# A change to a kernel

A Trainium2 kernel in Tile. Each change is traced through the code before it is run; then its result is given, and at the end why.

## The inputs

From the reference program:

~~~python
kernel_name = 'mk_conv_seq_d2_conv_nchw128_68a323'
~~~

The reference program's inputs, by name, type and shape:

~~~text
x: float32 [4, 128, 128, 128]
L0_conv_ln1_g: float32 [128]
L0_conv_ln1_b: float32 [128]
L0_conv_w_qkv: float32 [128, 384]
L0_conv_w_out: float32 [128, 128]
L0_conv_b_out: float32 [128]
L0_conv_ln2_g: float32 [128]
L0_conv_ln2_b: float32 [128]
L0_conv_w_p0: float32 [128, 256]
L0_conv_b_p0: float32 [256]
L0_conv_dw_k: float32 [256, 1, 5, 5]
L0_conv_bn_g: float32 [256]
L0_conv_bn_b: float32 [256]
L0_conv_w_p2: float32 [256, 128]
L0_conv_b_p2: float32 [128]
L1_conv_w1: float32 [128, 128, 3, 3]
L1_conv_w2: float32 [128, 128, 3, 3]
L1_conv_gamma1: float32 [128]
L1_conv_beta1: float32 [128]
L1_conv_gamma2: float32 [128]
L1_conv_beta2: float32 [128]
~~~

## The kernel

This version passes the check below. Parts that the changes do not touch are left out, as marked.

~~~python
from contextlib import ExitStack, nullcontext
import concourse.bass as bass
import concourse.tile as tile
from concourse import bass_isa, mybir
from concourse.masks import make_identity
from concourse._compat import with_exitstack
F32 = mybir.dt.float32
F8 = mybir.dt.float8e4
AF = mybir.ActivationFunctionType
ALU = mybir.AluOpType
AX = mybir.AxisListType
P = 128
HEADS = 4
HD = P // HEADS
RS = 16
STEP = RS - 2
NR = (P - RS) // STEP + 1
NT = RS * RS
RB = 4
LB = 8
NBLK = P // RB
NU2 = NBLK // 2
QW = P + 2
LN_EPS = 1e-5
BN_EPS = 1e-5
ROUND = 12582912.0
N_TAPS = 25
MAX_SCORE = 64.0
GR = 16
CW = P // 2
KD = 2 * (GR + 4)
NCK = 8
MANUAL = {mybir.EngineType.PE, mybir.EngineType.Activation, mybir.EngineType.DVE, mybir.EngineType.SP}
def row_chunks(start, stop, n=RB):
    return [(r, min(n, stop - r)) for r in range(start, stop, n)]
# ... lines 36 to 63 left out
):
    nc = tc.nc
    B = x.shape[0]
    PSUM = bass.MemoryType.PSUM
    tag = "s" if safe else "f"
    const = ctx.enter_context(tc.tile_pool(name=f"const_{tag}", bufs=1))
    dram = ctx.enter_context(
        tc.tile_pool(name=f"dram_{tag}", bufs=1, space=bass.MemoryType.DRAM)
    )
    xf_d = [dram.tile([P, P * P], F32, name=f"xf_d{b}") for b in range(B)]
    y2_d = [dram.tile([P + 4, 2, 2 * P, CW], F32, name=f"y2_d{b}") for b in range(B)]
    cv_d = [dram.tile([P // GR, 2 * P, GR * P], F32, name=f"cv_d{b}") for b in range(B)]
    dw_d = dram.tile([2 * NCK, KD, 3, 16 * 32], F32, name="dw_d")
    pad_d = dram.tile([2 * GR + 3, 7, 2 * P], F32, name="pad_d")
    band_d = dram.tile([32, 3, KD, 2 * P], F32, name="band_d")
    c1_d = [dram.tile([P, P * P], F32, name=f"c1_d{b}") for b in range(B - 1)]
    id_d = [dram.tile([P, P * P], F32, name=f"id_d{b}") for b in range(B)]
    def vector(v, name):
        n = v.shape[0] // P
        t = const.tile([P, n], F32, name=name)
        nc.sync.dma_start(out=t, in_=v.rearrange("(h p) -> p h", p=P))
        return t
    nc.scalar.preload_act_table_set("natural_log_exp_and_others")
    ident = const.tile([P, P], F32, name="ident")
    make_identity(nc, ident)
    ones = const.tile([P, HD], F32, name="ones")
    nc.vector.memset(ones, 1.0)
    eps_t = const.tile([P, 1], F32, name="eps_t")
    nc.vector.memset(eps_t, LN_EPS)
    mhalf = const.tile([P, 2], F32, name="mhalf")
    nc.vector.memset(mhalf, -0.5)
    wqkv = const.tile([P, 3 * P], F32, name="wqkv")
    nc.sync.dma_start(out=wqkv, in_=w_qkv)
    g1, b1 = vector(ln1_g, "g1"), vector(ln1_b, "b1")
    wo = const.tile([P, P], F32, name="wo")
# ... lines 99 to 101 left out
    wp0 = const.tile([P, 2, P], F32, name="wp0")
    nc.sync.dma_start(out=wp0, in_=w_p0.rearrange("p (h m) -> p h m", h=2))
    bp0 = vector(b_p0, "bp0")
    with (
        tc.tile_pool(name=f"prep_{tag}", bufs=1) as prep,
        tc.tile_pool(name=f"ps_p_{tag}", bufs=1, space=PSUM) as ps_p,
    ):
        center = prep.tile([P, P], F32, name="center")
        nc.vector.tensor_scalar(center, ident, -1.0 / P, None, ALU.add)
        nc.vector.tensor_scalar(wqkv[:, :P], wqkv[:, :P], float(HD) ** -0.5, None, ALU.mult)
        pb = ps_p.tile([P, 8], F32, name="pb")
        qb = const.tile([P, 1], F32, name="qb")
        nc.tensor.matmul(pb[:, 0:1], wqkv[:, :P], b1, start=True, stop=True)
        nc.vector.tensor_copy(qb, pb[:, 0:1])
        bv = prep.tile([P, 1], F32, name="bv")
# ... lines 117 to 120 left out
        for h in range(2):
            nc.tensor.matmul(pb[:, 3 + h : 4 + h], wp0[:, h, :], b2, start=True, stop=True)
        nc.vector.tensor_tensor(bp0, pb[:, 3:5], bp0, ALU.add)
        nc.vector.tensor_scalar(wqkv, wqkv, g1, None, ALU.mult)
        nc.vector.tensor_scalar(wp0, wp0, g2, None, ALU.mult)
        for w in (wqkv, wp0.rearrange("p h m -> p (h m)")):
            n = w.shape[1]
            pw = ps_p.tile([P, 3 * P], F32, name="pw")
            nc.tensor.matmul(pw[:, :n], center, w, start=True, stop=True)
            nc.vector.tensor_copy(w, pw[:, :n])
    quad = const.tile([P, HEADS], F32, name="quad")
    nc.vector.tensor_reduce(quad, ident.rearrange("p (q d) -> p q d", d=32), AX.X, ALU.add)
    bands = [(b, i) for b in range(B) for i in range(NR)]
    units = [(b, 0, P // GR) for b in range(B - 1)] + [(B - 1, g, n) for g, n in ((0, 4), (4, 2), (6, 2))]
    sctx = ctx.enter_context(ExitStack())
    st0 = sctx.enter_context(tc.tile_pool(name=f"st0_{tag}", bufs=1)).tile(
        [P, NCK, 2, 4, len(units), 6], F32, name="st0"
    )
    with ExitStack() as actx:
        pool = lambda name, bufs, **k: actx.enter_context(
            tc.tile_pool(name=f"{name}_{tag}", bufs=bufs, **k)
        )
        rp, op = pool("rp", 2), pool("op", 2)
        y2p, up, cp = pool("y2p", 1), pool("up", 3), pool("cp", 2)
        work, dev, xnp, xfp = pool("work", 1), pool("dev", 2), pool("xnp", 3), pool("xfp", 2)
        rowp = pool("rowp", 4, space=bass.MemoryType.DRAM)
        small = pool("small", 6)
        ps_s, ps_o, ps_m = (pool(n, k, space=PSUM) for n, k in (("ps_s", 1), ("ps_o", 1), ("ps_m", 3)))
        bctx = actx.enter_context(ExitStack())
        pool = lambda name, bufs: bctx.enter_context(tc.tile_pool(name=f"{name}_{tag}", bufs=bufs))
        xp, yp, sums = pool("xp", 2), pool("yp", 2), pool("sums", 1)
        att, attn_t, attn_v = pool("att", 2 if safe else 4), pool("attn_t", 2), pool("attn_v", 2)
        y2t = [[y2p.tile([P, RB, 2, CW], F32, name=f"y2_{h}{n}") for n in range(2)] for h in range(2)]
        stores = []
        xb, xr, yr, qs, kr, ob = {}, {}, {}, {}, {}, {}
        def scratch(n):
            return up.tile([P, 32 * CW], F32, name="u")[:, :n]
        def band_matrices():
            held = {}
            def zeros():
                zero = scratch(2 * 2 * 2 * CW)
                nc.gpsimd.memset(zero, 0.0)
                held["taps"] = taps = scratch(2 * P)[:N_TAPS]
                nc.sync.dma_start(out=taps, in_=dw_k.rearrange("c o i j -> (o i j) c"))
                n = (2 * GR + 3) * 7 * 2 * P // P
                nc.sync.dma_start(
                    out=pad_d.rearrange("y x c -> (y x c)").rearrange("(p n) -> p n", p=P),
                    in_=zero[:, :n],
                )
                held["zero"] = zero
            def edges(b):
                for d in (y2_d[b][0:2], y2_d[b][P + 2 :]):
                    nc.sync.dma_start(
                        out=d.rearrange("r e c x -> (r e c x)").rearrange("(p n) -> p n", p=P),
                        in_=held["zero"],
                    )
            def padded_taps():
                for dy in range(5):
                    nc.sync.dma_start(
                        out=pad_d[GR - 1 + dy, 1:6, :], in_=held["taps"][5 * dy : 5 * dy + 5, :]
                    )
            def by_outputs(ro):
                for eo in range(2):
                    nc.sync.dma_start(
                        out=band_d[2 * ro + eo].rearrange("s (r e) c -> s r (e c)", e=2),
                        in_=bass.AP(
                            pad_d.tensor,
                            pad_d[GR - 1 - ro, 1 - eo, 0:1].offset,
                            [[4 * P, 3], [7 * 2 * P, GR + 4], [1, 4 * P]],
                        ),
                    )
            def load(c, s):
                by_m = scratch(32 * 64)[:KD].rearrange("p (m c) -> p m c", m=32)
                nc.sync.dma_start(
                    out=by_m, in_=band_d[:, s, :, c : c + 64].rearrange("m p c -> p m c")
                )
                held[c, s] = by_m
            def turn(c, s, half):
                if half == 0:
                    held["c"] = scratch(32 * 64)[:KD]
# ... lines 201 to 211 left out
            def several(*steps):
                def run_all():
                    for s in steps:
                        s()
                return run_all
# ... lines 217 to 227 left out
        def quantised(n, w):
            q = const.tile([P, 9, P], F8, name=f"wq{n}")
            ks = const.tile([P, 1], F32, name=f"kscale{n}")
            wq.append(q)
            kscale.append(ks)
            held = {}
            def load():
                held["w"] = scratch(9 * P)
                nc.sync.dma_start(out=held["w"], in_=w)
            def largest():
                am = small.tile([P, 1], F32, name="am", bufs=2)
                nc.vector.tensor_reduce(am, held["w"], AX.X, ALU.max, apply_absolute_value=True)
                held["row"] = row = rowp.tile([4, 256], F32, name="row")
                store(row[0:1, :P].rearrange("a p -> p a"), am)
            def spread():
                row = held["row"]
                held["am"] = dev.tile([P, 256], F32, name="rstd")[:, :P]
                nc.sync.dma_start(out=held["am"], in_=bass.AP(row.tensor, row.offset, [[0, P], [1, P]]))
            def scales():
                alpha = held["alpha"] = small.tile([P, 1], F32, name="alpha", bufs=2)
                nc.vector.tensor_reduce(alpha, held["am"], AX.X, ALU.max)
                nc.vector.tensor_scalar(alpha, alpha, 1e-12, None, ALU.add)
                nc.vector.tensor_scalar(ks, alpha, 1.0 / 105.0, None, ALU.mult)
                held["ra"] = small.tile([P, 1], F32, name="ra", bufs=2)
                nc.vector.reciprocal(held["ra"], alpha)
            def clip():
                nc.vector.tensor_scalar(held["w"], held["w"], held["ra"], 1.0, ALU.mult, ALU.min)
            def widen():
                nc.vector.tensor_scalar(held["w"], held["w"], -1.0, 7.0, ALU.max, ALU.mult)
            def to_int():
                nc.vector.tensor_scalar(held["w"], held["w"], ROUND, None, ALU.add)
            def to_f8():
                nc.vector.tensor_scalar(
                    q.rearrange("p t o -> p (t o)"), held["w"], ROUND, None, ALU.subtract, saturate=False
                )
            def clip_all():
                scales()
                clip()
            return [load, largest, spread, clip_all, widen, to_int, to_f8]
        def normalise(src, n):
            held = {}
            w = n // 4
            def squares():
                held["sq"] = sq = work.tile([P, LB * P], F32, name="sq")
                nc.scalar.activation(sq[:, :n], src(), AF.Square)
            def variance():
                ps = ps_m.tile([P, 2, 256], F32, name="pm")
# ... lines 275 to 280 left out
                held["rstd"] = rstd = dev.tile([P, 256], F32, name="rstd")
# ... lines 282 to 287 left out
            def deviation():
                rstd = held.pop("rstd")[:, :w]
                nc.scalar.activation(rstd, rstd, AF.Ln, bias=eps_t)
                nc.scalar.activation(rstd, rstd, AF.Exp, scale=-0.5)
                held["row"] = row = rowp.tile([4, 256], F32, name="row")
                nc.scalar.dma_start(out=row[:, :w], in_=rstd[0:P:32, :])
            def spread():
                row = held.pop("row")
                held["xn"] = xn = xnp.tile([P, LB * P], F32, name="xn")
                nc.sync.dma_start(
                    out=xn[:, :n].rearrange("p (q w) -> p q w", q=4),
                    in_=bass.AP(row.tensor, row.offset, [[0, P], [256, 4], [1, w]]),
                )
            def scaled():
                xn = held.pop("xn")
                halves = [xn[:, hh * n // 2 : (hh + 1) * n // 2] for hh in range(2)]
                for hh, t in enumerate(halves):
                    nc.vector.tensor_tensor(t, t, src()[:, hh * n // 2 : (hh + 1) * n // 2], ALU.mult)
                return halves
            return squares, variance, deviation, spread, scaled
        def store(out, in_):
            stores.append((out, in_))
        def flush(n, engine=nc.sync):
            for out, in_ in stores[:n]:
                engine.dma_start(out=out, in_=in_)
            del stores[:n]
        def rows_of(t, r, n):
            return t[:, r : r + n, :].rearrange("p r c -> p (r c)")
        def windows(a, n):
            a = a[:, : n * P]
            return bass.AP(a.tensor, a.offset, [a.ap[0], [STEP, NR], [P, n], [1, RS]])
        def load_rows(pool, name, t, r, n):
            b, i = bands[t]
            xt = pool.tile([P, LB * P], F32, name=name)
            nc.sync.dma_start(
                out=xt[:, : n * P].rearrange("p (r c) -> p r c", c=P),
                in_=x[b, :, i * STEP + r : i * STEP + r + n, :],
            )
            return xt
        def row_blocks(t):
            return row_chunks(0 if bands[t][1] == 0 else 2, RS, LB)
        def load_ahead(t, n):
            if t + 1 < len(bands):
                nxt = row_blocks(t + 1)[n]
                xb[t + 1, nxt[0]] = load_rows(xp, "xt", t + 1, *nxt)
        def ln1_begin(t):
            b, i = bands[t]
            qs[t] = yp.tile([P, RS, P], F32, name="q")
            if i:
                nc.gpsimd.tensor_copy(rows_of(qs[t], 0, 2), rows_of(qs[t - 1], RS - 2, 2))
            for held, name in ((yr, "yr"), (kr, "kr")):
                held[t] = yp.tile([P, NR, RS, RS], F32, name=name)
                if i:
                    nc.gpsimd.tensor_copy(
                        held[t][:, :, 0:2, :], held[t - 1][:, :, RS - 2 :, :]
                    )
        def ln1_chunks(t):
            chunks = []
            for at, (r, n) in enumerate(row_blocks(t)):
                held = {}
                squares, variance, deviation, spread, scaled = normalise(lambda r=r, n=n: xb[t, r][:, : n * P], n * P)
                def second(r=r, n=n, at=at, held=held, scaled=scaled):
                    held["xn"] = scaled()
                    load_ahead(t, at)
                    for hh in range(2):
                        nc.gpsimd.tensor_copy(
                            yr[t][:, :, r + hh * n // 2 : r + (hh + 1) * n // 2, :],
                            windows(held["xn"][hh], n // 2),
                        )
                def project(m, hh, r=r, n=n // 2, held=held):
                    r = r + hh * n
                    pm = ps_m.tile([P, 512], F32, name="pm")
# ... lines 360 to 374 left out
        def post_begin(t):
            b, i = bands[t]
            rows = RS if i == NR - 1 else STEP
            o = ob[t]
            if i:
                nc.gpsimd.tensor_tensor(o[:, 0:2, :], o[:, 0:2, :], ob[t - 1][:, RS - 2 :, :], ALU.add)
                nc.gpsimd.tensor_scalar(o[:, 0:2, :], o[:, 0:2, :], 0.5, 1.0, ALU.mult, ALU.mult)
            seam = o[:, :rows, STEP : STEP * NR].rearrange("p r (j c) -> p r j c", c=STEP)[:, :, :, 0:2]
            nc.gpsimd.tensor_scalar(seam, seam, 0.5, 1.0, ALU.mult, ALU.mult)
        def finished(t):
            return row_chunks(0, RS if bands[t][1] == NR - 1 else STEP, LB)
        def fetch(t, n):
            xr[t, n] = load_rows(rp, "xr", t, *finished(t)[n])
        def post_chunks(t):
            b, i = bands[t]
            chunks = []
            for at, (r, n) in enumerate(finished(t)):
# ... lines 392 to 395 left out
                def project(hh, r=r, n=n, at=at, held=held):
                    if hh == 0:
                        held["xf"] = xfp.tile([P, LB * P], F32, name="xf")
                    px = slice(hh * n // 2 * P, (hh + 1) * n // 2 * P)
                    pm = ps_m.tile([P, 512], F32, name="pm")
# ... lines 401 to 410 left out
                def second(held=held, scaled=scaled):
                    held["xn"] = scaled()
                def p0(h, hh, r=r, n=n // 2, held=held):
                    row = i * STEP + r + hh * n
                    pm = ps_m.tile([P, 512], F32, name="pm")
# ... lines 416 to 420 left out
                    nc.scalar.activation(
                        y[:, :n],
                        pm[:, : n * P].rearrange("p (r c e) -> p r e c", r=n, e=2),
                        AF.Identity, bias=bp0[:, h : h + 1],
                    )
                    store(
                        y2_d[b][row + 2 : row + n + 2, :, h * P : (h + 1) * P, :].rearrange(
                            "r e p x -> p (r e) x"
                        ),
# ... lines 430 to 435 left out
            return chunks
        def weights(wt, k, jj, n, dma):
            for half in range(2):
                dma(
                    out=wt[64 * half : 64 * half + KD].rearrange("p s c m -> p s (c m)"),
                    in_=dw_d[2 * k + half, :, :, 256 * jj : 256 * (jj + n)],
                )
        def conv_steps(n, ahead=2, rest=None):
            b, g0, ng = units[n]
            nc_ = min(8, 32 // ng)
            tiles = [(k, jj, c) for k in range(NCK) for jj in range(2) for c in range(0, 8, nc_)]
            steps, U, W = [], {}, {}
            nj = nc_ // 4
            def load(at):
                k, jj, c = tiles[at]
                if rest:
                    W[k, jj] = rest[0][k][:, :, 8 * jj : 8 * jj + 8, :]
                    ut = rest[1].tile([P, ng * nc_ * CW], F32, name="u")
                else:
                    if c == 0:
                        W[k, jj] = up.tile([P, 3, 8, 32], F32, name="w")
                        weights(W[k, jj], k, jj, 1, nc.sync.dma_start)
                    ut = up.tile([P, 32 * CW], F32, name="u")[:, : ng * nc_ * CW]
                U[at] = ut = ut.rearrange("p (g c x) -> p g c x", g=ng, c=nc_)
                for half in range(2):
                    ch = 32 * k + 16 * half + 8 * jj + c
                    for a, z in ((0, GR), (GR, GR + 4)):
                        nc.sync.dma_start(
                            out=ut[64 * half + 2 * a : 64 * half + 2 * z].rearrange(
                                "p g c x -> p g (c x)"
                            ),
                            in_=bass.AP(
                                y2_d[b].tensor,
                                y2_d[b][GR * g0 + a, 0, ch, 0:1].offset,
                                [[2 * P * CW, 2 * (z - a)], [GR * 2 * 2 * P * CW, ng], [1, nc_ * CW]],
                            ),
                        )
            def products(at):
                k, jj, c0 = tiles[at]
                ut, wt = U.pop(at), W[k, jj]
                if rest:
                    sc = ps_s.tile([P, 2, 2, NT], F32, name=f"sc{at % 2}")
                    pc = [
                        sc[:, half].rearrange("p a n -> p (a n)")[:, : nj * ng * CW].rearrange(
                            "p (j g x) -> p j g x", j=nj, g=ng
                        )
                        for half in range(2)
                    ]
                else:
                    pc = [ps_m.tile([P, nj, ng, CW], F32, name="pm") for _ in range(2)]
                for j in range(nj):
                    for s, (a, z) in ((1, (0, CW)), (0, (1, CW)), (2, (0, CW - 1))):
                        for half in range(2):
                            hs = slice(64 * half, 64 * half + KD)
                            for q in range(4):
                                c = 4 * j + q
                                nc.tensor.matmul(
                                    pc[half][32 * q : 32 * q + 32, j, :, a:z],
                                    wt[hs, s, c0 + c, :], ut[hs, :, c, a + s - 1 : z + s - 1],
                                    start=(s == 1), stop=(s == 2),
                                )
                for half in range(2):
                    cv = (rest[1] if rest else cp).tile([P, nj, ng, CW], F32, name=f"c{half}")
                    nc.scalar.copy(
                        cv.rearrange("p j g x -> p (j g x)"), pc[half].rearrange("p j g x -> p (j g x)")
                    )
                    for j in range(nj):
                        nc.vector.bn_stats(
                            st0[:, k, half, 2 * jj + c0 // 4 + j, n, :], cv[:, j].rearrange("p g x -> p (g x)")
                        )
                        ch = 32 * k + 16 * half + 8 * jj + c0 + 4 * j
                        store(
                            bass.AP(
                                cv_d[b].tensor,
                                cv_d[b][g0, ch, 0:1].offset,
                                [[CW, P], [2 * P * GR * P, ng], [1, CW]],
                            ),
                            cv[:, j],
                        )
            def begin():
                for at in range(ahead):
                    load(at)
            steps.append(begin)
            for at in range(len(tiles)):
                def one(at=at):
                    if at + ahead < len(tiles):
                        load(at + ahead)
                    products(at)
                steps.append(one)
            return steps
        def attention(t):
            b, i = bands[t]
            S = {}
            def begin():
                ob[t] = op.tile([P, RS, P], F32, name="ob")
            def queries(j, hs, r=0, n=RS):
                return qs[t][hs, r : r + n, j * STEP : j * STEP + RS]
            def region(src, j):
                return src[t][:, j].rearrange("p r c -> p (r c)")
            def values_in(j):
                two = range(j, min(j + 2, NR))
                pv = ps_m.tile([P, 2, 2, P], F32, name="pm")
                for m in range(len(two)):
                    for c in range(2):
                        nc.tensor.matmul(
                            pv[:, m, c, :], region(yr, j + m)[:, c * P : (c + 1) * P], wqkv[:, 2 * P :],
                            start=True, stop=True,
                        )
                v = attn_v.tile([P, 2, 2, P], F32, name="v")
                nc.scalar.copy(v[:, : len(two)], pv[:, : len(two)])
                for m in range(len(two)):
                    S["v", j + m] = v[:, m]
            def scores(j):
                sc = [ps_s.tile([P, 2, 2, NT], F32, name=f"sc{p}") for p in range(2)]
# ... lines 550 to 558 left out
                for p in range(2):
                    pt = att.tile([P, 2, 2, NT], F32, name="pt")
                    nc.scalar.activation(pt, sc[p], AF.Exp)
                    S["pt", j].append(pt)
            def halves(j):
                S["sm", j] = []
                for p in range(2):
                    sm = sums.tile([P, 2, NT], F32, name=f"sm{p}")
                    pt = S["pt", j][p]
                    add = nc.vector.tensor_tensor if p else nc.gpsimd.tensor_tensor
                    add(sm, pt[:, :, 0, :], pt[:, :, 1, :], ALU.add)
                    S["sm", j].append(sm)
            def scores_safe(j):
                S["pt", j] = [att.tile([P, 2, 2, NT], F32, name="pt") for p in range(2)]
                qt = attn_t.tile([P, NT], F32, name="rd")
# ... lines 574 to 576 left out
                for h in range(HEADS):
                    hs = slice(h * HD, (h + 1) * HD)
                    sc = ps_s.tile([P, 2, 2, NT], F32, name=f"sc{h % 2}")
# ... lines 580 to 585 left out
                    nmax = small.tile([P, 2], F32, name="nmax")
                    nc.vector.tensor_reduce(nmax, sc[:, 0], AX.X, ALU.max, negate=True)
                    pr = attn_t.tile([P, 2, NT], F32, name="pr")
                    den = small.tile([P, 2], F32, name="den")
# ... lines 590 to 605 left out
            def values(j):
                pt, v = S.pop(("pt", j)), S.pop(("v", j))
                po = ps_o.tile([P, 2, NT], F32, name="po")
                for kc in range(2):
                    for h in range(HEADS):
                        hs = slice(h * HD, (h + 1) * HD)
                        nc.tensor.matmul(
                            po[hs, 0, :], v[:, kc, hs], pt[h // 2][:, h % 2, kc, :],
                            start=(kc == 0), stop=(kc == 1),
                        )
                if not safe:
                    sm = S.pop(("sm", j))
                    for h in range(HEADS):
                        hs = slice(h * HD, (h + 1) * HD)
                        nc.tensor.matmul(
                            po[hs, 1, :], ones, sm[h // 2][:, h % 2, :], start=True, stop=True
                        )
                o, po_ = ob[t], po[:, 0, :].rearrange("p (r c) -> p r c", c=RS)
                new = o[:, :, j * STEP + 2 if j else 0 : j * STEP + RS]
                part = attn_t.tile([P, RS, 2], F32, name="part")
                if safe:
                    nc.vector.tensor_copy(new, po_[:, :, 2 if j else 0 :])
                    if j:
                        nc.vector.tensor_copy(part, po_[:, :, 0:2])
                else:
                    rd = sums.tile([P, NT], F32, name="rd")
                    nc.vector.reciprocal(rd, po[:, 1, :])
                    rd_ = rd.rearrange("p (r c) -> p r c", c=RS)
                    nc.vector.tensor_tensor(new, po_[:, :, 2 if j else 0 :], rd_[:, :, 2 if j else 0 :], ALU.mult)
                    if j:
                        nc.vector.tensor_tensor(part, po_[:, :, 0:2], rd_[:, :, 0:2], ALU.mult)
                if j:
                    seam = o[:, :, j * STEP : j * STEP + 2]
                    nc.gpsimd.tensor_tensor(seam, seam, part, ALU.add)
# ... lines 640 to 643 left out
        def beside(t):
            one = list(early) if t else ln1_chunks(1)
            early[:] = ln1_chunks(t + 2) if t + 2 < T else []
            two = post_chunks(t - 1) if t else []
            had = len(todo)
            if t >= 2:
                b, i = bands[t - 2]
                if i == NR - 1 and b < B - 1:
                    todo.extend(conv_steps(b))
                    share[0] = NR if b < B - 2 else 5
                elif b == B - 1 and i == 4:
                    todo.extend(conv_steps(B - 1))
                    share[0] = 2
                elif b == B - 1 and i == 6:
                    todo.extend(conv_steps(B))
                    share[0] = 1
            fresh = len(todo) > had
            n = len(todo) // share[0] if fresh else -(-len(todo) // max(share[0], 1))
            conv = [todo.pop(0) for _ in range(n)]
            share[0] -= 1
            a1, a2 = one if one else ([None] * 9,) * 2
            b1, b2 = two if two else ([None] * 11,) * 2
            if t == T:
                return [
                    *conv, *left, *b1[:2], *b2[:2], b1[2], b1[3], b2[2], b2[3], b1[4], b2[4], b1[5], b2[5],
                    b1[6], *b1[7:], b2[6], *b2[7:],
                ]
            c = [[] for _ in range(NR)]
            d = [[] for _ in range(NR)]
            twice = len(conv) > NR
            for j in sorted((1, 3, 5, 7, 8, 4, 6, 2, 0)[: len(conv)]):
                c[j] = [conv.pop(0)]
                d[j] = [conv.pop(0)] if twice and j and conv else []
            x1 = lambda: fetch(t, 0)
            x2 = lambda: fetch(t, 1)
            f, left[:] = list(left), b2[7:]
            s1 = early[0][0] if early else None
            plan = [
                ([a1[1]], [], f, [*c[0], a1[2]]),
                ([], [a1[3], *c[1]], [], [a2[0]]),
                ([a2[1]], [a1[4]], b1[:2], [*c[2], a2[2]]),
                ([], [a2[3], *c[3]], [], [b1[2]]),
                ([b1[3]], [a2[4]], [*a1[5:], *b2[:2]], [*c[4], b1[4]]),
                ([], [b1[5], *c[5]], [], [b2[2]]),
                ([b2[3]], [b1[6]], a2[5:], [*c[6], b2[4]]),
                ([], [b2[5], x1, *c[7]], [], []),
                ([], [b2[6], x2], b1[7:], [*c[8], s1]),
            ]
            if t == 0:
                plan[0] = ([], [], [], [*c[0], *a1[:3]])
            if t <= NR:
                left[:] = [*b1[9:], *b2[7:]]
                full = (f[:3], f[3:], b1[:2], a1[5:7], a1[7:], b2[:2], a2[5:7], a2[7:], b1[7:9])
                plan = [(one, two, w, four) for (one, two, three, four), w in zip(plan, full)]
            return [(one, two, three, four + d[j]) for j, (one, two, three, four) in enumerate(plan)]
        def run(steps):
            for s in steps:
                if s:
                    n = len(stores)
                    s()
                    flush(n)
        T = len(bands)
        todo, share, left, early = [], [0], [], []
        wq, kscale, tail = [], [], []
        one, two = quantised(0, w1), quantised(1, w2)
        for n in range(len(one) + 1):
            todo += one[n : n + 1] + two[max(n - 1, 0) : n]
        todo += band_matrices()
        share[0] = NR + 1
        for blk in row_blocks(0):
            xb[0, blk[0]] = load_rows(xp, "xt", 0, *blk)
        bng, bnb = vector(bn_g, "bng"), vector(bn_b, "bnb")
        wp2 = const.tile([P, 2, P], F32, name="wp2")
        nc.sync.dma_start(out=wp2, in_=w_p2.rearrange("(h p) m -> p h m", p=P))
        bp2 = vector(b_p2, "bp2")
        ga1, be1 = vector(gamma1, "ga1"), vector(beta1, "be1")
        ga2, be2 = vector(gamma2, "ga2"), vector(beta2, "be2")
        with nullcontext() if safe else tc.manual_schedule(engines=MANUAL):
            ln1_begin(0)
            for steps in zip(*ln1_chunks(0)):
                run(steps)
            last = None
            for t in range(T):
                flush(len(stores))
                scores, halves, values_in, values = attention(t)
                if t + 1 < T:
                    ln1_begin(t + 1)
                for j, side in enumerate(beside(t)):
                    scores(j)
                    if last:
                        last()
                    run(side[0])
                    halves(j)
                    if j == 0 and t:
                        post_begin(t - 1)
                    run(side[1])
                    if j % 2 == 0:
                        values_in(j)
                    run(side[2])
                    run(side[3])
                    last = lambda j=j, values=values: values(j)
            last()
            post_begin(T - 1)
            flush(len(stores))
            bctx.close()
            tail += [actx.enter_context(tc.tile_pool(name=f"late{n}_{tag}", bufs=n)) for n in (1, 4)]
            all_w = [tail[0].tile([P, 3, 16, 32], F32, name=f"w{k}") for k in range(NCK)]
            for k in range(NCK // 2):
                weights(all_w[k], k, 0, 2, nc.sync.dma_start)
            run(beside(T))
            flush(len(stores))
            run(todo)
            for n, s in enumerate(conv_steps(len(units) - 1, 4, (all_w, tail[1]))):
                s()
                flush(len(stores), nc.scalar)
                if n < NCK // 2:
                    weights(all_w[NCK // 2 + n], NCK // 2 + n, 0, 2, nc.sync.dma_start)
            flush(len(stores))
    def affine(mean, var, n, gamma, beta, name):
        rs = const.tile([P, n], F32, name=f"rs{name}")
        nc.vector.tensor_scalar(rs, var, BN_EPS, None, ALU.add)
        nc.gpsimd.tensor_tensor(rs, rs, mhalf[:, :n], ALU.pow)
        scale = const.tile([P, n], F32, name=f"scale{name}")
        nc.vector.tensor_tensor(scale, rs, gamma, ALU.mult)
        shift = const.tile([P, n], F32, name=f"shift{name}")
        nc.vector.tensor_tensor(shift, mean, scale, ALU.mult)
        nc.vector.tensor_tensor(shift, beta, shift, ALU.subtract)
        return scale, shift
    def batchnorm(st, gamma, beta, ks, times, name):
        mv = const.tile([P, 2], F32, name=f"mv{name}")
        ks2 = const.tile([P, 1], F32, name=f"ks2{name}")
        gk = const.tile([P, 2], F32, name=f"gk{name}")
        bt = const.tile([P, 1], F32, name=f"bt{name}")
        at = B * NBLK - 8
        def before():
            nc.vector.tensor_tensor(ks2, ks, ks, ALU.mult)
            for n, sign in enumerate((1.0, -1.0)):
                nc.vector.tensor_scalar(gk[:, n : n + 1], gamma, ks, sign * times, ALU.mult, ALU.mult)
            nc.vector.tensor_scalar(bt, beta, times, None, ALU.mult)
        def most():
            nc.vector.bn_aggr(mv, st[:, :at, :].rearrange("p c s -> p (c s)"))
            half = at * RB * P / 2.0
            for n in range(2):
                e = st[:, at - 1, 3 * n : 3 * n + 3]
                nc.vector.memset(e[:, 0:1], half)
                nc.vector.tensor_copy(e[:, 1:2], mv[:, 0:1])
                nc.vector.tensor_scalar(e[:, 2:3], mv[:, 1:2], half, None, ALU.mult)
        def rest():
            nc.vector.bn_aggr(mv, st[:, at - 1 :, :].rearrange("p c s -> p (c s)"))
            rs = const.tile([P, 1], F32, name=f"rs{name}")
            nc.vector.tensor_scalar(rs, mv[:, 1:2], ks2, BN_EPS, ALU.mult, ALU.add)
            nc.gpsimd.tensor_tensor(rs, rs, mhalf[:, :1], ALU.pow)
            scale = const.tile([P, 2], F32, name=f"scale{name}")
            nc.vector.tensor_scalar(scale, gk, rs, None, ALU.mult)
            shift = const.tile([P, 1], F32, name=f"shift{name}")
            nc.vector.scalar_tensor_tensor(
                shift, mv[:, 0:1], scale[:, 1:2], bt, ALU.mult, ALU.add
            )
            return scale[:, 0:1], shift
        return before, most, rest
    mv0 = const.tile([P, 2, 2], F32, name="mv0")
    with (
        tc.tile_pool(name=f"bn0_{tag}", bufs=1) as bn0,
        tc.tile_pool(name=f"ps_q_{tag}", bufs=1, space=PSUM) as ps_q,
    ):
        nk = NCK * 2 * 4
        mv = bn0.tile([P, 2, nk], F32, name="mvp")
# ... lines 811 to 813 left out
        sq = bn0.tile([P, nk], F32, name="sqp")
        nc.vector.tensor_tensor(sq, mv[:, 0, :], mv[:, 0, :], ALU.mult)
        nc.vector.tensor_tensor(mv[:, 1, :], mv[:, 1, :], sq, ALU.add)
        all1 = bn0.tile([P, 1], F32, name="all1")
        nc.vector.memset(all1, 1.0 / 32)
        pq = ps_q.tile([P, 2, 2], F32, name="pq")
        for m in range(2):
            ex = bn0.tile([P, nk, 4], F32, name=f"ex{m}")
# ... lines 822 to 830 left out
        sq0 = bn0.tile([P, 2], F32, name="sq0")
# ... lines 832 to 835 left out
    if not safe:
        with (
            tc.tile_pool(name="prep2", bufs=1) as prep,
            tc.tile_pool(name="ps_p2", bufs=1, space=PSUM) as ps_p,
        ):
            sq = prep.tile([P, 2 * P], F32, name="sq")
            nc.vector.tensor_tensor(sq, wqkv[:, : 2 * P], wqkv[:, : 2 * P], ALU.mult)
            all1 = prep.tile([P, P], F32, name="all1")
            nc.vector.memset(all1, 1.0)
            pn = ps_p.tile([P, 2 * P], F32, name="pn")
            nc.tensor.matmul(pn, all1, sq, start=True, stop=True)
            norm = prep.tile([P, 2 * HEADS], F32, name="norm")
# ... lines 848 to 850 left out
            mask = prep.tile([P, HEADS], F32, name="mask")
# ... lines 852 to 854 left out
            qb2 = prep.tile([P, 1], F32, name="qb2")
            nc.vector.tensor_tensor(qb2, qb, qb, ALU.mult)
            nc.vector.tensor_scalar(mask, mask, qb2, None, ALU.mult)
            pq = ps_p.tile([P, HEADS], F32, name="pq")
            nc.tensor.matmul(pq, all1, mask, start=True, stop=True)
            bound = prep.tile([P, HEADS], F32, name="bound")
# ... lines 861 to 863 left out
            top = prep.tile([P, 1], F32, name="top")
# ... lines 865 to 868 left out
    st1 = const.tile([P, B * NBLK, 6], F32, name="st1")
    st2 = const.tile([P, B * NBLK, 6], F32, name="st2")
    q1p = ctx.enter_context(tc.tile_pool(name="q1p", bufs=1))
    def padded(pool, name):
        q = pool.tile([P, QW, QW], F8, name=name)
        nc.gpsimd.memset(q[:, 0, :], 0.0)
        nc.gpsimd.memset(q[:, QW - 1, :], 0.0)
        nc.gpsimd.memset(q[:, 1 : QW - 1, 0:1], 0.0)
        nc.gpsimd.memset(q[:, 1 : QW - 1, QW - 1 :], 0.0)
        return q
    U = 2 * RB * P
    units = [(b, k) for b in range(B) for k in range(NU2)]
    def pixels(k):
        return slice(k * U, (k + 1) * U)
    def rows_in(q, k):
        return q[:, 1 + 2 * RB * k : 1 + 2 * RB * (k + 1), 1 : 1 + P]
    def conv3x3(pool, n, w):
        b, k = units[n]
        pc = pool.tile([P, 2, RB, P], F32, name="pc")
        for h in range(2):
            r = (2 * k + h) * RB
            for t in range(9):
                dy, dx = divmod(t, 3)
                nc.tensor.matmul(
                    pc[:, h], w[:, t, :], q1[b][:, r + dy : r + dy + RB, dx : dx + P],
                    start=(t == 0), stop=(t == 8),
                )
        return pc.rearrange("p h r c -> p h (r c)")
    def stats_of(st, n, pc):
        for h in range(2):
            nc.vector.bn_stats(st[:, 2 * n + h, :], pc[:, h])
    def to_int(q, a):
        nc.vector.tensor_scalar(
            q, a.rearrange("p (r c) -> p r c", c=P), ROUND, None, ALU.subtract, saturate=False
        )
    c1_s = q1p.tile([P, P * P], F32, name="c1_s")
# ... lines 905 to 907 left out
    def gelu_stage():
        with (
            tc.tile_pool(name="ld", bufs=3) as ld,
            tc.tile_pool(name="bw", bufs=2) as bw,
            tc.tile_pool(name="ps_b", bufs=2, space=PSUM) as ps_b,
            tc.tile_pool(name="ps_c", bufs=2, space=PSUM) as ps_c,
        ):
            loaded, stores = {}, []
            def load(n):
                b, k = units[n]
                cv = ld.tile([P, 2, U], F32, name="cv")
                nc.sync.dma_start(
                    out=cv,
                    in_=cv_d[b][k // 2].rearrange("(h p) n -> p h n", p=P)[:, :, pixels(k % 2)],
                )
                xf = ld.tile([P, U], F32, name="xfl")
                nc.sync.dma_start(out=xf, in_=xf_d[b][:, pixels(k)])
                loaded[n] = cv, xf
            def gelus(n):
                cv = loaded[n][0]
                for h in range(2):
                    nc.scalar.activation(
                        cv[:, h], cv[:, h], AF.Gelu, bias=sh0[:, h : h + 1], scale=sc0[:, h : h + 1]
                    )
                nc.scalar.activation(cv, cv, AF.Gelu)
            def second_projection(n):
                b, k = units[n]
                cv, xf = loaded.pop(n)
                pb = ps_b.tile([P, 2, RB * P], F32, name="pb")
# ... lines 937 to 942 left out
                y = bw.tile([P, U], F32, name="y")
# ... lines 944 to 949 left out
                a = bw.tile([P, U], F32, name="a")
# ... lines 951 to 953 left out
            def quantise(n, a):
                b, k = units[n]
                nc.vector.tensor_scalar(a, a, 15.0, ROUND, ALU.mult, ALU.add)
                to_int(rows_in(q1[b], k), a)
            def keep(n, pc):
                b, k = units[n]
                c = c1_s[:, pixels(k)] if b == B - 1 else bw.tile([P, U], F32, name="c1")
                nc.scalar.copy(c, pc.rearrange("p h n -> p (h n)"))
                if b < B - 1:
                    stores.append((c1_d[b][:, pixels(k)], c))
# ... lines 964 to 988 left out
    def last_stages():
        with (
            tc.tile_pool(name="fp", bufs=3) as fp,
            tc.tile_pool(name="zp", bufs=4) as zp,
            tc.tile_pool(name="idp", bufs=8) as idp,
            tc.tile_pool(name="ps_d", bufs=4, space=PSUM) as ps_d,
        ):
# ... lines 996 to 1000 left out
            def load_first(n):
                b, k = units[n]
                if b == B - 1:
                    firsts[n] = c1_s[:, pixels(k)]
                else:
                    firsts[n] = fp.tile([P, U], F32, name="c1l")
                    nc.sync.dma_start(out=firsts[n], in_=c1_d[b][:, pixels(k)])
            def load_id(at):
                b, k = units[order[at]]
                idt[at] = idp.tile([P, U], F32, name="idt")
                nc.sync.dma_start(out=idt[at], in_=id_d[b][:, pixels(k)])
# ... lines 1012 to 1035 left out
            for at, n in enumerate(order):
                b, k = units[n]
                pc = conv3x3(ps_d, n, wq[1]).rearrange("p h n -> p (h n)") if b < B - 1 else c1_s[:, pixels(k)]
                z = zp.tile([P, U], F32, name="z")
# ... lines 1040 to 1049 left out
def conv_seq_kernel(tc: tile.TileContext, *args: bass.AP):
    nc = tc.nc
    with tc.tile_pool(name="flag", bufs=1) as fp:
        flag = fp.tile([1, 1], mybir.dt.int32, name="flag")
        layers(tc, False, flag, *args)
        large = nc.values_load(flag[0:1, 0:1])
        with tc.If(large > 0):
            layers(tc, True, flag, *args)
_INS = [
# ... lines 1059 to 1063 left out
def kernel(**inputs):
# ... lines 1065 to 1071 left out
    for name in _INS:
# ... lines 1073 to 1078 left out
        args.append(nc.dram_tensor(f"in_{name}_dram", a.shape, _mybir.dt.from_np(a.dtype), kind="ExternalInput").ap())
    args.append(nc.dram_tensor("out_0_dram", tuple(inputs["x"].shape), _mybir.dt.float32, kind="ExternalOutput").ap())
# ... lines 1081 to 1085 left out
~~~

## The check

Each version is built for the chip and then run in the instruction-level simulator with its race detector on. The run must end, and the outputs must be finite and agree with the reference within bounds. A version can fail by a data race, a semaphore race, a deadlock, NaN or inf, wrong values, a read of memory that it has not written, or a refusal by the build. The simulator fills memory that was never written with NaN and refuses most reads of bytes that still belong to an earlier tile. Tile gives a tile its slot at its first write; tiles of one tag take their slots in the order in which the code first writes them, while other ready work may be reordered; a deadlock over slots is found when the kernel is built.

## Change 1, to the kernel above

~~~diff
--- before.py
+++ after.py
@@ -141,7 +141,7 @@
             tc.tile_pool(name=f"{name}_{tag}", bufs=bufs, **k)
         )
         rp, op = pool("rp", 2), pool("op", 2)
-        y2p, up, cp = pool("y2p", 1), pool("up", 3), pool("cp", 2)
+        y2p = pool("y2p", 1)
         work, dev, xnp, xfp = pool("work", 1), pool("dev", 2), pool("xnp", 3), pool("xfp", 2)
         rowp = pool("rowp", 4, space=bass.MemoryType.DRAM)
         small = pool("small", 6)
@@ -149,6 +149,7 @@
         bctx = actx.enter_context(ExitStack())
         pool = lambda name, bufs: bctx.enter_context(tc.tile_pool(name=f"{name}_{tag}", bufs=bufs))
         xp, yp, sums = pool("xp", 2), pool("yp", 2), pool("sums", 1)
+        up, cp = pool("up", 3), pool("cp", 2)
         att, attn_t, attn_v = pool("att", 2 if safe else 4), pool("attn_t", 2), pool("attn_v", 2)
         y2t = [[y2p.tile([P, RB, 2, CW], F32, name=f"y2_{h}{n}") for n in range(2)] for h in range(2)]
         stores = []
@@ -440,7 +441,25 @@
                     out=wt[64 * half : 64 * half + KD].rearrange("p s c m -> p s (c m)"),
                     in_=dw_d[2 * k + half, :, :, 256 * jj : 256 * (jj + n)],
                 )
-        def conv_steps(n, ahead=2, rest=None):
+        def depthwise(outs, wt, ut, n):
+            for j in range(n // 4):
+                for s, (a, z) in ((1, (0, CW)), (0, (1, CW)), (2, (0, CW - 1))):
+                    for half in range(2):
+                        hs = slice(64 * half, 64 * half + KD)
+                        for q in range(4):
+                            c = 4 * j + q
+                            nc.tensor.matmul(
+                                outs[half][32 * q : 32 * q + 32, j, :, a:z],
+                                wt[hs, s, c, :], ut[hs, :, c, a + s - 1 : z + s - 1],
+                                start=(s == 1), stop=(s == 2),
+                            )
+        def input_of(b, g, ng, ch, n, a, z):
+            return bass.AP(
+                y2_d[b].tensor,
+                y2_d[b][GR * g + a, 0, ch, 0:1].offset,
+                [[2 * P * CW, 2 * (z - a)], [GR * 2 * 2 * P * CW, ng], [1, n * CW]],
+            )
+        def conv_steps(n, ahead=2):
             b, g0, ng = units[n]
             nc_ = min(8, 32 // ng)
             tiles = [(k, jj, c) for k in range(NCK) for jj in range(2) for c in range(0, 8, nc_)]
@@ -448,14 +467,10 @@
             nj = nc_ // 4
             def load(at):
                 k, jj, c = tiles[at]
-                if rest:
-                    W[k, jj] = rest[0][k][:, :, 8 * jj : 8 * jj + 8, :]
-                    ut = rest[1].tile([P, ng * nc_ * CW], F32, name="u")
-                else:
-                    if c == 0:
-                        W[k, jj] = up.tile([P, 3, 8, 32], F32, name="w")
-                        weights(W[k, jj], k, jj, 1, nc.sync.dma_start)
-                    ut = up.tile([P, 32 * CW], F32, name="u")[:, : ng * nc_ * CW]
+                if c == 0:
+                    W[k, jj] = up.tile([P, 3, 8, 32], F32, name="w")
+                    weights(W[k, jj], k, jj, 1, nc.sync.dma_start)
+                ut = up.tile([P, 32 * CW], F32, name="u")[:, : ng * nc_ * CW]
                 U[at] = ut = ut.rearrange("p (g c x) -> p g c x", g=ng, c=nc_)
                 for half in range(2):
                     ch = 32 * k + 16 * half + 8 * jj + c
@@ -464,38 +479,15 @@
                             out=ut[64 * half + 2 * a : 64 * half + 2 * z].rearrange(
                                 "p g c x -> p g (c x)"
                             ),
-                            in_=bass.AP(
-                                y2_d[b].tensor,
-                                y2_d[b][GR * g0 + a, 0, ch, 0:1].offset,
-                                [[2 * P * CW, 2 * (z - a)], [GR * 2 * 2 * P * CW, ng], [1, nc_ * CW]],
-                            ),
+                            in_=input_of(b, g0, ng, ch, nc_, a, z),
                         )
             def products(at):
                 k, jj, c0 = tiles[at]
                 ut, wt = U.pop(at), W[k, jj]
-                if rest:
-                    sc = ps_s.tile([P, 2, 2, NT], F32, name=f"sc{at % 2}")
-                    pc = [
-                        sc[:, half].rearrange("p a n -> p (a n)")[:, : nj * ng * CW].rearrange(
-                            "p (j g x) -> p j g x", j=nj, g=ng
-                        )
-                        for half in range(2)
-                    ]
-                else:
-                    pc = [ps_m.tile([P, nj, ng, CW], F32, name="pm") for _ in range(2)]
-                for j in range(nj):
-                    for s, (a, z) in ((1, (0, CW)), (0, (1, CW)), (2, (0, CW - 1))):
-                        for half in range(2):
-                            hs = slice(64 * half, 64 * half + KD)
-                            for q in range(4):
-                                c = 4 * j + q
-                                nc.tensor.matmul(
-                                    pc[half][32 * q : 32 * q + 32, j, :, a:z],
-                                    wt[hs, s, c0 + c, :], ut[hs, :, c, a + s - 1 : z + s - 1],
-                                    start=(s == 1), stop=(s == 2),
-                                )
+                pc = [ps_m.tile([P, nj, ng, CW], F32, name="pm") for _ in range(2)]
+                depthwise(pc, wt[:, :, c0:], ut, nc_)
                 for half in range(2):
-                    cv = (rest[1] if rest else cp).tile([P, nj, ng, CW], F32, name=f"c{half}")
+                    cv = cp.tile([P, nj, ng, CW], F32, name=f"c{half}")
                     nc.scalar.copy(
                         cv.rearrange("p j g x -> p (j g x)"), pc[half].rearrange("p j g x -> p (j g x)")
                     )
@@ -523,6 +515,66 @@
                     products(at)
                 steps.append(one)
             return steps
+        def conv_rest(n, w_t, u_t, c_t):
+            b, g0, ng = units[n]
+            early = 5
+            at = GR + 2
+            def load(k, a, z, g, m):
+                for half in range(2):
+                    ch = 32 * k + 16 * half
+                    nc.sync.dma_start(
+                        out=U[k][64 * half + 2 * a : 64 * half + 2 * z, g : g + m].rearrange(
+                            "p g c x -> p g (c x)"
+                        ),
+                        in_=input_of(b, g0 + g, m, ch, 16, a, z),
+                    )
+            U = [u_t.tile([P, ng, 16, CW], F32, name=f"u{k}") for k in range(NCK)]
+            W = [w_t.tile([P, 3, 16, 32], F32, name=f"w{k}") for k in range(NCK)]
+            for k in range(NCK):
+                weights(W[k], k, 0, 2, nc.gpsimd.dma_start)
+            for k in range(early):
+                load(k, 0, at, 0, 1)
+            def late(k):
+                if k < early:
+                    load(k, 0, at, 1, 1)
+                    load(k, at, GR + 4, 0, ng)
+                else:
+                    load(k, 0, GR, 0, ng)
+                    load(k, GR, GR + 4, 0, ng)
+            def step(k):
+                sc = ps_s.tile([P, 2, 2, NT], F32, name=f"sc{k % 2}")
+                pc = [
+                    sc[:, half].rearrange("p a n -> p (a n)").rearrange("p (j g x) -> p j g x", j=4, g=ng)
+                    for half in range(2)
+                ]
+                depthwise(pc, W[k], U[k], 16)
+                for half in range(2):
+                    cv = c_t.tile([P, 4, ng, CW], F32, name=f"c{half}")
+                    nc.scalar.copy(
+                        cv.rearrange("p j g x -> p (j g x)"), pc[half].rearrange("p j g x -> p (j g x)")
+                    )
+                    for j in range(4):
+                        nc.vector.bn_stats(
+                            st0[:, k, half, j, n, :], cv[:, j].rearrange("p g x -> p (g x)")
+                        )
+                    engine = (nc.sync, nc.scalar)[half]
+                    for g in range(ng):
+                        engine.dma_start(
+                            out=bass.AP(
+                                cv_d[b].tensor,
+                                cv_d[b][g0 + g, 32 * k + 16 * half, 0:1].offset,
+                                [[CW, P], [4 * GR * P, 4], [1, CW]],
+                            ),
+                            in_=cv[:, :, g],
+                        )
+            def run_all():
+                for k in range(4):
+                    late(k)
+                for k in range(NCK):
+                    step(k)
+                    if k + 4 < NCK:
+                        late(k + 4)
+            return run_all
         def attention(t):
             b, i = bands[t]
             S = {}
@@ -704,7 +756,7 @@
                     flush(n)
         T = len(bands)
         todo, share, left, early = [], [0], [], []
-        wq, kscale, tail = [], [], []
+        wq, kscale = [], []
         one, two = quantised(0, w1), quantised(1, w2)
         for n in range(len(one) + 1):
             todo += one[n : n + 1] + two[max(n - 1, 0) : n]
@@ -743,22 +795,15 @@
                     run(side[3])
                     last = lambda j=j, values=values: values(j)
             last()
+            assert not todo
+            flush(len(stores))
             post_begin(T - 1)
-            flush(len(stores))
             bctx.close()
-            tail += [actx.enter_context(tc.tile_pool(name=f"late{n}_{tag}", bufs=n)) for n in (1, 4)]
-            all_w = [tail[0].tile([P, 3, 16, 32], F32, name=f"w{k}") for k in range(NCK)]
-            for k in range(NCK // 2):
-                weights(all_w[k], k, 0, 2, nc.sync.dma_start)
+            pools = [actx.enter_context(tc.tile_pool(name=f"late{n}_{tag}", bufs=n)) for n in (1, 2)]
+            rest = conv_rest(len(units) - 1, pools[0], pools[0], pools[1])
             run(beside(T))
             flush(len(stores))
-            run(todo)
-            for n, s in enumerate(conv_steps(len(units) - 1, 4, (all_w, tail[1]))):
-                s()
-                flush(len(stores), nc.scalar)
-                if n < NCK // 2:
-                    weights(all_w[NCK // 2 + n], NCK // 2 + n, 0, 2, nc.sync.dma_start)
-            flush(len(stores))
+            rest()
     def affine(mean, var, n, gamma, beta, name):
         rs = const.tile([P, n], F32, name=f"rs{name}")
         nc.vector.tensor_scalar(rs, var, BN_EPS, None, ALU.add)
~~~

### Trace

1. The diff, hunk by hunk.
 - Pools `up` (3) and `cp` (2) move from `actx` to `bctx`, so they close at `bctx.close()`.
 - The matmul loop becomes `depthwise(outs, wt, ut, n)`, and the source pattern becomes `input_of(b, g, ng, ch, n, a, z)`.
 - `conv_steps` loses its `rest` branch, leaving tags `w`, `u`, `pm`, `c0`, `c1`.
 - New `conv_rest` has tiles `u0..u7`, `w0..w7` and `c0/c1`, PSUM `sc0/sc1`, direct `cv_d` stores, and weights on gpsimd.
 - `tail` goes.
 - At the end: `assert not todo`, a flush before `post_begin(T - 1)`, pools `late1` and `late2`, then `conv_rest`, `run(beside(T))` and `rest()`.

2. Will the assertion hold? `T = 9*B`, and `units` ends with indices B-1 (0,4), B (4,2) and B+1 (6,2).
 - At t = T-3 (i == 4), `conv_steps(B - 1)` has 16 tiles plus `begin`, 17 steps. `share[0] = 2` takes 8.
 - At t = T-2 the remaining 9 are taken.
 - At t = T-1 (i == 6), 17 more steps arrive with `share[0] = 1`, so `n = 17`. `c` takes 9 and `d` takes 8 (every j except 0).
 - The earlier 33 steps with share 5 go out as 6, 7, 7, 7, 6, by t = 9(B-1)+5.
 `todo` is empty at the assertion, and `run(todo)` had nothing to run.

3. Does anything use `up` or `cp` after they close? `scratch` and the `conv_steps` closures are the users, and all of them are in the drained `todo`. Pending `cv` stores are issued by `flush(len(stores))` before `bctx.close()`. `post_begin` adds no store and works on `ob` from `op`, which stays in `actx`. Closed by the place of the flush.

4. Space. Late pools in bytes per partition:
 - `u`: 2*16*64*4 = 8192, times 8 = 65536.
 - `w`: 3*16*32*4 = 6144, times 8 = 49152.
 - `c0/c1`: 4*2*64*4 = 2048, times 2 tags and 2 slots = 8192.
 - Sum 122880.
 `bctx` in the fast pass:
 - `xp` 8192; `yp` 2*(8192+9216+9216) = 53248; `sums` 2048+2048+1024 = 5120.
 - `att` 16384; `attn_t` at least 256; `attn_v` 4096.
 - `up` 3*(8192+3072) = 33792; `cp` 8192.
 - Sum 129280.
 The new phase is 6400 bytes below the phase it replaces. The safe pass has a smaller `att`, more in `attn_t` and hidden lines, but its late phase is the same 122880, over the same printed `const` and `actx` bytes as in the fast pass and two more small tags, `nmax` and `den`.

5. `depthwise` from `conv_steps`: `wt[:, :, c0:]` then `c = 4*j + q` gives `c0 + c`, as before. For `c0 = 4`, `nc_ = 4`, the columns are 4..7 of 8. Closed.
 From `conv_rest`, n = 16 gives j = 0..3. `pc[half]` is 4*2*64 = 512 fp32 from `sc[:, half]`, exactly one 2 KiB bank. Each (quadrant, j) group starts with s = 1, and its s = 0 and s = 2 products follow before the next j. By the Trainium skill's PSUM page, `first_mm` clears bits over bank and quadrant. The earlier j is already complete, so nothing is lost.

6. New stores: `cv[:, :, g]` is [P, 4, 64]. The destination `[[CW, P], [4*GR*P, 4], [1, CW]]` starts at `cv_d[b][g0+g, 32k+16half, 0]`. The step of one channel is GR*P = 2048 elements. Partition 32q+m with m in 0..31 lands at q*2048 + m*64, since 32*64 = 2048, and j steps four channels. This agrees with the old start `ch = ... + 4*j`. The statistics index `st0[:, k, half, j, n, :]` has j 0..3, as old `2*jj + c0//4 + j`. Closed.

7. Weights: `weights(W[k], k, 0, 2, nc.gpsimd.dma_start)` reads columns 0..511 of `dw_d`, F32 to F32, in reach of a Pool DMA. `dw_d` was built by the first `todo` steps. Each `w{k}` is one tile used by one step. No slot is requested twice, so no wait cycle arises here.

8. `input_of` strides: one row of `y2_d` is 2*2P*CW elements and the e step is 2*P*CW, so `2*(z-a)` entries cover rows a..z-1. In bounds: the last late load covers padded rows 96+16+16..96+16+19 = 128..131 of 132.

9. Which rows does the early load read, and are they written? In the body of `conv_rest`, not in `run_all`:
 `for k in range(early): load(k, 0, at, 0, 1)` with `at = GR + 2` = 18, g0 = 6. The padded rows are 96..113.
 The writer is `store(y2_d[b][row + 2 : row + n + 2, ...])` in `p0`, with `row = i * STEP + r + hh * n`. Band i = 7 has chunks (0,8) and (8,6). The first gives image rows 98..105, padded 100..107. The second gives image rows 106..111, padded 108..113.

10. When does the second chunk's `p0` of band 7 run? `beside(T - 1)` takes `two = post_chunks(T - 2)`. Its list has 11 entries: two projections, five of the normalisation with `second` last at index 6, then four `p0` (2 h by 2 hh) at 7..10. The assembly of that list is left out, but the `[None] * 11` fallback and the plan's `b2[5]`, `b2[6]`, `b1[7:]` fit it. The plan for t = T-1 runs `b2[:2]`, `b2[2]` to `b2[6]` and `b1[7:]`, and assigns `left[:] = b2[7:]`. That remainder is executed only as `*left` in the list of `beside(T)`.
 The new order is `rest = conv_rest(...)`, then `run(beside(T))`. Padded rows 108..113 are therefore read before any instruction writes them. The flush before `bctx.close()` cannot help, because those stores have not yet been appended.

11. Could something else supply the rows? `edges(b)` writes only padded rows 0..1 and 130..131. `y2_d[B-1]` is its own DRAM tile with bufs=1. Bands before 7 end at image row 97. Nothing else writes 108..113.
 Dependencies follow program order, so the later store waits for the read rather than the reverse.

12. Is the bad part repaired before use? For k < 5, `late(k)` loads `(0, at, 1, 1)`, which is group 1, and `(at, GR + 4, 0, ng)`, which is rows 18 and 19. Group 0, rows 12..17 (partitions 24..35 and 88..99) of `U[0]..U[4]` keep the early contents. `step(0)` multiplies them over `hs` of KD = 40 partitions. Every output of group 0 contracts over all 40, so even a zero band weight times NaN gives NaN.

13. For k = 5..7 all loads are in `late`, called from `rest()` after `run(beside(T))` and its flush. They are ordered after the stores. The `late(k)` calls for k < 5 read band 8's rows by then as well.

14. Weighing. The assertion, the space, the PSUM layout and the pool closures hold. The early load of padded rows 108..113 precedes its writer in the program on every schedule, for k = 0..4. The simulator's fill of never-written memory makes those bytes NaN. Unless the run stops on them first, they reach the matmuls, `cv_d` and the batch statistics, and so every output channel. It could also be named as an unwritten read. The expected form is a NaN met on the way.

Verdict before the run: it produces NaN or inf (chance of passing: 4 in 100).

### Result

The version produced NaN or inf.

~~~text
NonfiniteError: y2_d3_71 has 12288 nan elements, 33.33333333333333%
~~~

## Trying a fix

Step 10 found this. In `y2_d3_71`, 36864 elements fit one early load: 36 partitions of 16*64. The 12288 NaN are 12 partitions, padded rows 108..113. A repair must end that load at row 107; lowering `at` also widens `late`.

~~~diff
--- before.py
+++ after.py
@@ -519,5 +519,5 @@
             b, g0, ng = units[n]
             early = 5
-            at = GR + 2
+            at = GR - 4
             def load(k, a, z, g, m):
                 for half in range(2):
~~~

With `at` = 12 the early load covers padded rows 96..107, whose last stores come from `b1[7:]` in `beside(T - 1)` and are flushed before `bctx.close()`. `late` then fetches rows 108..115 of group 0 and 124..131 of group 1, after the flush behind `beside(T)`. The two loads fill partitions 0..23 and 24..39 of each half, without gap or overlap. No tile or space total changes. A fault in the new stores that the NaN hid remains the main risk. Chance of passing: 91 in 100.

The patched version passed the check.

The run confirms that ending the early loads at row 107 suffices in the simulator; the patched version was not run on a chip. The patch cures the fault: rows 108..113 are now read by `late`, after their stores. It gives up the early fetch of those six rows for `k` 0..4. Ending the load at row 107 is not the only repair, as the text before the run had it: moving the `conv_rest` call behind `run(beside(T))` and its flush would also place the reads after the stores, but it would give up every early load. That version was not run.

## Why change 1 failed

The rule is the code's program order: a read placed before its only writer gets no wait on it. In the kernel before change 1, the last unit's loads came after `run(beside(T))` and its flush, which protected them. A chip would be harmed too, since stale DRAM would enter the matmuls; in the failing version `late(k)` never reloads group 0's rows 108..113.

The trace in hindsight. Steps 9 and 10 decided it, and step 12 added that `late(k)` does not refresh the rows. Step 10 rested on the left-out assembly of the `post_chunks` list; the share of NaN in the message bears that reading out. Step 4 left hidden lines of the safe pass uncounted; the patched version, with the same pools, settles the space. Its pass also bears out the assertion, the pool move and the store pattern of steps 2, 3 and 6 in the simulator.

To carry over. When a load is moved up in program order, list the bytes that it covers and find where their stores are issued, deferred steps and leftovers carried in a list such as `left` included. The load must come after every store whose data it needs.
